# A change to a kernel

A Trainium2 kernel in raw Bass. Each change is traced through the code before it is run; then its result is given, and at the end why.

## The inputs

From the reference program:

~~~python
kernel_name = 'mk_gnn_preln_d2_gnn_r64_2fb2da'
~~~

The reference program's inputs, by name, type and shape:

~~~text
x: float32 [50000, 64]
src: int32 [25000]
dst: int32 [25000]
edge_attr_64: float32 [25000, 64]
L0_gnn_Ws: float32 [4, 64, 256]
L0_gnn_attn_l: float32 [4, 4, 64]
L0_gnn_attn_r: float32 [4, 4, 64]
L0_gnn_gat_bias: float32 [4, 256]
L0_gnn_h_bias: float32 [64]
L1_gnn_W_full: float32 [192, 128]
L1_gnn_b_full: float32 [128]
L1_gnn_bn1_g: float32 [128]
L1_gnn_bn1_b: float32 [128]
L1_gnn_bn2_g: float32 [64]
L1_gnn_bn2_b: float32 [64]
~~~

## The kernel

This version passes the check below. Parts that the changes do not touch are left out, as marked.

~~~python
from contextlib import ExitStack
import concourse.bass as bass
from concourse import mybir
ALU = mybir.AluOpType
ACT = mybir.ActivationFunctionType
F32 = mybir.dt.float32
I32 = mybir.dt.int32
U8 = mybir.dt.uint8
BF16 = mybir.dt.bfloat16
AX_X = mybir.AxisListType.X
P = 128
D = 64
H = 4
L = 4
ROW = D + H
EDGE_W = D + 2 * H
# ... lines 17 to 20 left out
TPG = 4
GE = TPG * P
HALF_E = GE // 2
G = TILES // TPG
EP = TILES * P
# ... lines 26 to 29 left out
NODE_T = 8
GN = NODE_T * P
NODE_T2 = 4
GN2 = NODE_T2 * P
# ... lines 34 to 39 left out
def at(k, back=0):
    return k + (AHEAD + 1 - back)
def pipelined(eng, stages, down=False, lead=4, slots=2):
    for i in range(G + lead):
        for lag, fn in stages:
            k = i - lag
            if 0 <= k < G:
                fn(k, G - 1 - k if down else k, k % slots, k // slots)
# ... lines 48 to 55 left out
def build(nc, x, src, dst, edge_attr, Ws, attn_l, attn_r, gat_bias, h_bias, W_full, b_full,
# ... lines 57 to 59 left out
    LAST_P = (N - (G - 1) * GN) // NODE_T
    LAST_E = E - (G - 1) * GE
    LAST_P2 = (N - (2 * G - 1) * GN2) // NODE_T2
    assert (2 * G - 1) * GN2 + LAST_P2 * NODE_T2 == N and 0 < LAST_P2 <= P
# ... lines 64 to 95 left out
    with top:
        wide = mem(top, "wide", [P, EP + 1])
# ... lines 98 to 100 left out
        ident = mem(top, "ident", [P, P])
# ... lines 102 to 104 left out
        w_row = mem(top, "w_row", [P, L, ROW])
        w_edge = mem(top, "w_edge", [D, L, EDGE_W])
        w_edge_full = mem(top, "w_edge_full", [P, L, EDGE_W])
# ... lines 108 to 110 left out
        w_node = mem(top, "w_node", [D + 1, D])
# ... lines 112 to 134 left out
        bank = [banks[:, n] for n in range(8)]
        by_head = ident[0:Q, 0:Q].rearrange("p (s h) -> p h s", h=H)
# ... lines 137 to 148 left out
        with ExitStack() as st:
            pad_i = mem(st, "pad_i", [1, 512], I32)
            last_keep = mem(st, "last_keep", [1, 4], U8)
            w_raw = wide[:, 1024:2048].rearrange("p (l h o) -> p l h o", l=L, h=H)
            a_raw = wide[:, 2048:4096].rearrange("p (n l o) -> p n l o", n=2, l=L)
            prod = wide[:, 0:L * H * D].rearrange("p (l n) -> p l n", l=L)
# ... lines 155 to 166 left out
            rows_f = wide[0:HALF + 1, 4096:5120].rearrange("p (n a q) -> p n a q", n=4, a=2)
# ... lines 168 to 194 left out
            def _(pool):
# ... lines 196 to 206 left out
                pool.memset(ident[:], 0.0).then_inc(consts_set, 1)
                pool.wait_ge(consts_set, 12)
                pool.affine_select(out=ident[:], in_=ident[:], compare_op=ALU.not_equal, fill=1.0, base=0,
# ... lines 210 to 257 left out
            def _(v):
# ... lines 259 to 307 left out
                link(v.memset(w_row[:], 0.0))
                link(v.memset(w_first[:], 0.0))
                eye = ident[0:D, 0:D].unsqueeze(1).broadcast_to([D, L, D])
                v.tensor_copy(w_row[0:D, :, 0:D], eye).then_inc(dve_step, 1)
                v.tensor_copy(w_row[0:D, 0:L - 1, D:ROW], a_sum[0:D, 0, 1:L]).then_inc(dve_step, 1)
                v.tensor_copy(w_edge[:, :, 0:D], eye).then_inc(dve_step, 1)
                v.tensor_copy(w_edge[:, :, D:D + H], a_sum[0:D, 1]).then_inc(dve_step, 1)
                v.tensor_tensor(w_edge[:, :, D + H:EDGE_W], a_sum[0:D, 0], a_sum[0:D, 1], ALU.add).then_inc(dve_step, 1)
# ... lines 316 to 318 left out
                v.tensor_copy(chain_t[:, 0], ident[0:D, 0:D]).then_inc(dve_step, 1)
# ... lines 320 to 322 left out
                v.memset(w_edge_full[0:D], 0.0).then_inc(full_set, 1)
                v.tensor_copy(w_edge_full[D:P], w_edge[:]).then_inc(full_set, 1)
                v.tensor_copy(w_row[D:P, :, 0:D], w_sum[D:P]).then_inc(dve_step, 1)
                count[0] += 1
                assert count[0] == WEIGHTS_SUMMED, count
                for l in range(L):
# ... lines 329 to 336 left out
                    if l < L - 1:
                        v.tensor_copy(w_row[D:P, l, D:ROW], bank[4][0:D, 0:H]).then_inc(dve_step, 1)
                    else:
                        v.memset(w_row[D:P, l, D:ROW], 0.0).then_inc(dve_step, 1)
# ... lines 341 to 343 left out
                    else:
                        v.tensor_copy(w_node[0:D], bank[4][0:D, 128:128 + D]).then_inc(dve_step, 1)
                        v.tensor_copy(w_node[D:D + 1], bank[4][0:1, 256:256 + D]).then_inc(dve_step, 1)
                        v.tensor_copy(const_row[:], bank[4][:, 384:384 + D]).then_inc(dve_step, 1)
            @block.tensor
            def _(t):
                t.wait_ge(ident_ready, 1)
                for n, src_rows in enumerate((0, 1, 3)):
                    t.wait_ge(dve_step, ROWS_CONVERTED if n == 2 else LISTS_CONVERTED)
                    for a in range(2):
                        last = t.transpose(bank[n][:, a * HALF:(a + 1) * HALF], rows_f[0:HALF, src_rows, a], ident[0:HALF, 0:HALF])
# ... lines 355 to 358 left out
                for l in range(L):
                    t.wait_ge(dve_step, base + 8 * l)
                    t.matmul(bank[3][0:D, 0:D], w_sum[0:D, l], ident[0:D, 0:D], start=True, stop=True)
# ... lines 362 to 364 left out
                    if l < L - 1:
                        t.matmul(bank[4][0:D, 0:H], wsum_t[:, l], w_row[0:D, l, D:ROW], start=True, stop=True)
                    t.matmul(bank[4][0:D, 128:128 + ROW], chain_t[:, l + 1], w_row[0:D, l], start=True, stop=True)
                    t.matmul(bank[4][0:1, 256:256 + ROW], const_h[:, l + 1:l + 2], w_row[0:D, l], start=True, stop=True)
                    of = w_edge[:, l + 1, D + H:] if l < L - 1 else ident[0:D, 0:D]
                    t.matmul(bank[4][:, 384:384 + of.shape[-1]], c_rep[:], of, start=True, stop=True).then_inc(pe_step, 1)
        with ExitStack() as st:
            SLOTS = X_SLOTS
# ... lines 373 to 384 left out
            open_f = wide[0:Q, 44 * GE + 1:44 * GE + 1 + 2 * CE].rearrange("p (n c) -> p n c", n=2)
# ... lines 386 to 416 left out
            def _(sp):
                def load(k, g, s, turn):
                    sp.wait_ge(reached_ready, at(k, back=1))
                    sp.sem_inc(sp_paced, 1)
                    sp.dma_start(sources[:], lanes(src_pad[bass.ds(k * GE, GE)], HALF)).then_inc(sources_in, 16)
                def save_x(k, g, s, turn):
                    sp.wait_ge(gathered[s], turn * (16 * 8) + 16 * 8)
                    sp.sem_inc(sp_paced, 1)
                    sp.dma_start(x_dst.rearrange("p (t f) -> p t f", f=D)[:, bass.ds(k * TPG, TPG)], got[:, s]).then_inc(x_saved[s], 16)
                def save_mid(k, g, s, turn):
                    sp.wait_ge(centered, at(k))
                    sp.sem_inc(sp_paced, 1)
                    sp.dma_start(x_mid.rearrange("p (t f) -> p t f", f=D)[:, bass.ds(k * TPG, TPG)], norm[:, k % 2, :, 1]).then_inc(mid_saved[k % 2], 16)
                def save(k, g, s, turn):
                    sp.wait_ge(rows_ready, at(k))
                    sp.sem_inc(sp_paced, 1)
                    for l in range(L - 1):
                        sp.dma_start(tables[l][0:EP].rearrange("(p t) w -> p t w", p=P)[:, bass.ds(k * TPG, TPG)],
# ... lines 435 to 440 left out
                pipelined(sp, ((0, load_gates), (0, load), (1, save_x), (1, save_mid), (2, save)), slots=SLOTS)
# ... lines 442 to 445 left out
            def _(v):
# ... lines 447 to 450 left out
                def center(k, g, s, turn):
# ... lines 452 to 454 left out
                    v.tensor_reduce(stat[:, h, 0, :, 0], edge[:, bass.ds(k * TPG, TPG), 0:D], AX_X, ALU.add)
# ... lines 456 to 459 left out
                    for n, rows in enumerate((edge[:, bass.ds(k * TPG, TPG), 0:D], got[:, s])):
# ... lines 461 to 466 left out
                def normalize(k, g, s, turn):
# ... lines 468 to 474 left out
                    v.scalar_tensor_tensor(out=edge[:, bass.ds(k * TPG, TPG), 0:D], in0=norm[:, h, :, 0], scalar=1.0, in1=norm[:, h, :, 1],
# ... lines 476 to 481 left out
                def look_up(k, g, s, turn):
                    v.wait_ge(searched, at(k))
                    tiles = bass.ds(k * TPG, TPG)
# ... lines 485 to 495 left out
                def gate_tables(k, g, s, turn):
# ... lines 497 to 502 left out
                    if k == TABLES_AT:
# ... lines 504 to 506 left out
                        link(v.tensor_tensor_scan(out=open_f[:, 0], data0=keep_u[:, 0:CE], data1=keep_u[:, 0:CE], initial=1.0, op0=ALU.mult, op1=ALU.min))
                        link(v.tensor_tensor_scan(out=open_f[:, 1, ::-1], data0=keep_u[:, 1:CE + 1][:, ::-1], data1=keep_u[:, 1:CE + 1][:, ::-1],
# ... lines 509 to 519 left out
                pipelined(v, ((1, center), (0, mark_reached), (1, variance), (1, normalize), (1, look_up), (1, gate_tables)), slots=SLOTS)
            @block.scalar
            def _(s_):
# ... lines 523 to 534 left out
                def take(k, g, s, turn):
                    s_.wait_ge(norm_in_psum, at(k))
                    s_.wait_ge(edges_in_psum, at(k, back=1))
                    s_.activation(norm_t[:], bank[0][:], ACT.Copy).then_inc(norm_t_ready, 1)
                    s_.activation(wide[D:P, bass.ds(k * GE + 1, GE)], bank[0][D:P, :], ACT.Copy).then_inc(wide_ready, 1)
                def edge_out(k, g, s, turn):
                    tiles = bass.ds(k * TPG, TPG)
# ... lines 542 to 544 left out
                    for n in range(2):
                        last = s_.activation(chain_rows[:, :, 2 * n:2 * n + 2].rearrange("p l t w -> p t l w"),
                                             made[:, n, :, 0:CHAIN_W].rearrange("p t (l w) -> p t l w", w=ROW), ACT.Copy)
                    last.then_inc(rows_ready, 1)
                    s_.activation(edge[:, tiles, D:ROW].rearrange("p (b t) h -> p b t h", b=2), made[:, :, :, CHAIN_W:CHAIN_W + H], ACT.Copy)
                    s_.activation(self_logit[:, tiles].rearrange("p (b t) h -> p b t h", b=2), made[:, :, :, CHAIN_W + H:], ACT.Copy).then_inc(logits_ready, 1)
                pipelined(s_, ((1, squares), (1, scales), (2, edge_out), (1, take)), slots=SLOTS)
            @block.tensor
            def _(t_):
                for signal in (norm_in_psum, edges_in_psum, searched):
                    t_.sem_inc(signal, AHEAD)
                def transposes(k, g, s, turn):
                    t_.wait_ge(normed, at(k))
                    t_.wait_ge(wide_ready, at(k, back=1))
                    for t in range(TPG):
                        last = t_.transpose(bank[0][:, t * P:(t + 1) * P], norm[:, k % 2, t].rearrange("p e f -> p (e f)"), ident[:])
# ... lines 561 to 583 left out
                pipelined(t_, ((1, transposes), (0, search), (1, edges), (1, gate_ends)), slots=SLOTS)
        got_mem.close()
        def load_alpha(sp, alpha_of, alpha_in, k):
            for half in range(2):
                heads = alpha_rows.rearrange("(n half) e -> half n e", half=2)[half, :, bass.ds(k * GE, GE)]
                sp.dma_start(alpha_of[k % len(alpha_in)][half * D:(half + 1) * D],
                             heads.unsqueeze(0).broadcast_to([D, 2, GE])).then_inc(alpha_in[k % len(alpha_in)], 16)
        def softmax_weights(l, alpha_of, alpha_in):
            with ExitStack() as st:
# ... lines 593 to 626 left out
                def _(v):
# ... lines 628 to 643 left out
                    def local(gate, op0, op1, start, values):
                        v.tensor_tensor_scan(out=fwd[:], initial=start, data0=gate[:, 0:CE], data1=values, op0=op0, op1=op1).then_inc(scanned, 1)
                        v.tensor_tensor_scan(out=rev[:, ::-1], initial=start, data0=gate[:, 1:CE + 1][:, ::-1], data1=values[:, ::-1],
                                             op0=op0, op1=op1).then_inc(scanned, 1)
                    def chain_ends(n, op0, op1, start):
                        v.wait_ge(ends_t, 2 * n + 2)
                        v.tensor_tensor_scan(out=ends[:, 0], data0=carry_in[:, 2 - 2 * n], data1=bank[0][0:1, 0:Q], initial=start, op0=op0, op1=op1)
                        link(v.tensor_tensor_scan(out=ends[:, 1, ::-1], data0=carry_in[:, 3 - 2 * n, ::-1], data1=bank[1][0:1, 0:Q][:, ::-1],
# ... lines 652 to 682 left out
                def _(s_):
                    for n in range(2):
                        for m in range(2):
                            cols = GE if m == 0 else CE - GE
                            s_.wait_ge(logit_t, 2 * n + m + 1)
                            s_.activation(logit[:, n, m * GE:m * GE + cols], bank[2 * n + m][0:Q, 0:cols], ACT.Copy).then_inc(logit_ready, 1)
# ... lines 689 to 699 left out
                def _(t):
                    for n in range(2):
                        t.wait_ge(leaky_ready, CT * (n + 1))
                        for b in range(CT):
                            last = t.transpose(bank[2 * n + b // 4][0:Q, (b % 4) * P:(b % 4 + 1) * P], leaky[:, n, b], ident[:])
# ... lines 705 to 716 left out
        def messages(l, alpha_of, alpha_in):
            width = ROW if l < L - 1 else D
            first_row = EP if l < L - 1 else N
            with ExitStack() as st:
# ... lines 721 to 725 left out
                keep = mem(st, f"keep_{l}", [D, 2, GE], U8)
# ... lines 727 to 769 left out
                def _(sp):
# ... lines 771 to 776 left out
                    def load(k, g, s, turn):
                        sp.wait_ge(summed, at(k, back=2))
                        sp.sem_inc(sp_paced, 1)
                        sp.dma_start(keep[:, s], lanes(keep_row[bass.ds(g * GE, GE)], D)).then_inc(keep_in[s], 16)
                    def load_x(k, g, s, turn):
                        if last_step:
                            sp.wait_ge(x_added, at(k, back=2))
                            sp.sem_inc(sp_paced, 1)
                            sp.dma_start(x_again[:, s], x_dst.rearrange("p (t f) -> p t f", f=D)[:, bass.ds(g * TPG, TPG)]).then_inc(x_in[s], 16)
                    def save(k, g, s, turn):
                        sp.wait_ge(x_added if last_step else rows_ready, at(k))
                        sp.sem_inc(sp_paced, 1)
                        sp.dma_start(tables[l][first_row:first_row + EP].rearrange("(p t) w -> p t w", p=P)[:, bass.ds(g * TPG, TPG)],
# ... lines 790 to 792 left out
                    pipelined(sp, ((0, next_alpha), (1, load), (4, save), (2, load_x)))
# ... lines 794 to 796 left out
                def _(v):
# ... lines 798 to 807 left out
                    def scan(k, g, s, turn):
# ... lines 809 to 811 left out
                        for half, done in enumerate((half_summed, summed)):
# ... lines 813 to 815 left out
                            v.tensor_tensor_scan(out=wide[0:D, bass.ds(first + 1, HALF_E)], data0=keep[:, s, half * HALF_E:(half + 1) * HALF_E],
                                                 data1=bank[2 + s][half * D:(half + 1) * D, 0:HALF_E], initial=wide[0:D, bass.ds(first, 1)],
                                                 op0=ALU.mult, op1=ALU.add).then_inc(done, 1)
                    def stage(k, g, s, turn):
                        v.wait_ge(rows_in_psum, at(k))
                        v.wait_ge(saved[s], turn * 16 + 32)
                        here = bank[4 + s][:, 0:TPG * width].rearrange("p (t w) -> p t w", w=width)
                        v.tensor_tensor(rows[:, s], here, const_row[:].unsqueeze(1).broadcast_to([P, TPG, D]), ALU.add).then_inc(rows_ready, 1)
# ... lines 824 to 826 left out
                    v.memset(wide[0:D, 0:1], 0.0).then_inc(sp_paced, 1)
                    pipelined(v, ((0, scale), (1, scan)) + (((2, stage),) if last_step else ()))
                @block.scalar
                def _(s_):
# ... lines 831 to 833 left out
                    def twice(k, g, s, turn):
                        s_.wait_ge(source_in_psum, at(k, back=2))
                        s_.activation(source[:, s].rearrange("p t (n f) -> p t n f", n=2),
                                      edge[:, bass.ds(g * TPG, TPG), 0:D].unsqueeze(2).broadcast_to([P, TPG, 2, D]), ACT.Copy).then_inc(source_ready, 1)
                    def stage(k, g, s, turn):
                        s_.wait_ge(rows_in_psum, at(k))
                        s_.wait_ge(saved[s], turn * 16 + 32)
                        s_.sem_inc(act_paced, 1)
                        s_.activation(rows[:, s], bank[4 + s][:, 0:TPG * width].rearrange("p (t w) -> p t w", w=width), ACT.Copy).then_inc(rows_ready, 1)
                    pipelined(s_, ((0, twice),) + (() if last_step else ((3, stage),)))
                @block.tensor
                def _(t_):
                    for signal in (source_in_psum, message_ready, rows_in_psum):
                        t_.sem_inc(signal, AHEAD)
                    def transpose(k, g, s, turn):
                        t_.wait_ge(source_ready, at(k))
                        t_.wait_ge(scaled_ready, at(k, back=2))
                        for t in range(TPG):
                            last = t_.transpose(bank[6 + s][:, t * P:(t + 1) * P], source[:, s, t], ident[:])
                        last.then_inc(source_in_psum, 1)
                    def message(k, g, s, turn):
                        t_.wait_ge(scaled_ready, at(k))
                        t_.wait_ge(summed, at(k, back=2))
                        for pair in range(2):
                            for half in range(2):
                                last = t_.matmul(bank[2 + s][half * D:(half + 1) * D, 0:HALF_E], w_heads[:, l, pair],
                                                 scaled_t[:, s, pair, half * HALF_E:(half + 1) * HALF_E], start=pair == 0, stop=pair == 1)
                        last.then_inc(message_ready, 1)
                    def next_rows(k, g, s, turn):
                        t_.wait_ge(summed, at(k))
                        t_.wait_ge(rows_ready, at(k, back=2))
                        for t in range(TPG):
                            last = t_.matmul(bank[4 + s][:, t * width:(t + 1) * width], wide[:, bass.ds(g * GE + 1 + t * P, P)], w_row[:, l, 0:width],
                                             start=True, stop=True)
                        last.then_inc(rows_in_psum, 1)
# ... lines 869 to 875 stand in the diff
                    return lambda k, g, s, turn: fn(k, g, k % NODE_SLOTS, k // NODE_SLOTS) if k < groups else None
                nodes = mem(st, f"nodes_{l}", [P, NODE_SLOTS, NODE_T2, D])
                x1_out = mem(st, f"x1_out_{l}", [P, 2, NODE_T2, 2 * D])
                n_norm = mem(st, f"n_norm_{l}", [P, NODE_SLOTS, NODE_T2, D + 1])
                n_square = mem(st, f"n_square_{l}", [P, NODE_T2, D])
                n_norm_t = mem(st, f"n_norm_t_{l}", [D + 1, GN2])
                n_stat = mem(st, f"n_stat_{l}", [P, NODE_SLOTS, 3, NODE_T2])
                n_logs = mem(st, f"n_logs_{l}", [P, NODE_T2])
                nodes_in = [sem(st, f"nodes_in_{l}_{s}") for s in range(NODE_SLOTS)]
                x1_saved = [sem(st, f"x1_saved_{l}_{s}") for s in range(2)]
                ones_set = sem(st, f"ones_set_{l}")
                n_summed, n_centered, n_squared, n_summed2, n_logged, n_rstd, n_normed, n_in_psum, n_t_ready, n_out, x1_ready = [
                    sem(st, f"n_{name}_{l}") for name in ("summed", "centered", "squared", "summed2", "logged", "rstd", "normed",
                                                         "in_psum", "t_ready", "out", "x1_ready")]
                keep = mem(st, f"keep_next_{l}", [D, 2, GE], U8)
                h_new = mem(st, f"h_new_{l}", [D, 2, GE])
                keep_in = [sem(st, f"next_in_{l}_{s}") for s in range(SLOTS)]
                gathered = [pool_dma_sem(f"rows_gathered_{l}_{s}") for s in range(SLOTS)]
                through = sem(st, f"through_{l}")
                ended_ready = sem(st, f"ended_ready_{l}")
                spread_out = sem(st, f"spread_{l}")
                wide_ready = sem(st, f"wide_ready_{l}")
                dst_in_psum = sem(st, f"dst_in_psum_{l}")
                self_ready = sem(st, f"self_ready_{l}")
                sp_paced = sem(st, f"sp_paced2_{l}")
                act_paced = sem(st, f"act_paced2_{l}")
                block = st.enter_context(nc.Block(no_gpsimd_drain=True))
                @block.gpsimd
                def _(pool):
                    for k in range(G):
                        g, s = G - 1 - k, k % SLOTS
                        if k >= SLOTS:
                            pool.wait_ge(gathered[s], 16 * TPG * (k // SLOTS))
                            pool.wait_ge(spread_out, at(k, back=SLOTS))
                        for t in range(TPG):
                            at_tile = TPG * g + t
                            pool.indirect_dma_start(
                                out=edge[:, at_tile], out_offset=None, in_=tables[l],
                                in_offset=bass.IndirectOffsetOnAxis(ap=row_of_source[:, at_tile:at_tile + 1], axis=0),
                            ).then_inc(gathered[s], 16)
                @block.sync
                def _(sp):
                    def load(k, g, s, turn):
                        sp.wait_ge(spread_out, at(k, back=2))
                        sp.sem_inc(sp_paced, 1)
                        sp.dma_start(keep[:, s % 2], lanes(keep_row[bass.ds(g * GE + 1, GE)], D)).then_inc(keep_in[s], 16)
                    def load_nodes(k, g, s, turn):
                        used = LAST_P2 if first_group + k == 2 * G - 1 else P
                        sp.wait_ge(x1_ready, k + (AHEAD + 1) - NODE_SLOTS if k >= NODE_SLOTS else 1)
                        sp.sem_inc(sp_paced, 1)
                        sp.dma_start(nodes[0:used, s], x[bass.ds((k + first_group) * GN2, used * NODE_T2)].rearrange("(p j) f -> p j f", j=NODE_T2)).then_inc(nodes_in[s], 16)
                    def save_nodes(k, g, s, turn):
                        used = LAST_P2 if first_group + k == 2 * G - 1 else P
                        sp.wait_ge(x1_ready, at(k))
                        sp.sem_inc(sp_paced, 1)
                        sp.dma_start(tables[L - 1][bass.ds((k + first_group) * GN2, used * NODE_T2)].rearrange("(p j) f -> p j f", j=NODE_T2),
                                     x1_out[0:used, s % 2, :, 0:D]).then_inc(x1_saved[s % 2], 16)
                        sp.dma_start(node_rows[bass.ds((k + first_group) * GN2, used * NODE_T2)].rearrange("(p j) f -> p j f", j=NODE_T2),
                                     x1_out[0:used, s % 2]).then_inc(x1_saved[s % 2], 16)
# ... lines 935 to 941 stand in the diff
                def _(t_):
# ... lines 943 to 973 stand in the diff
                        v.sem_inc(signal, AHEAD)
                    v.memset(h_new[:, 1, 0:1], 0.0).then_inc(sp_paced, 1)
# ... lines 976 to 992 stand in the diff
                        v.tensor_tensor(edge[:, tiles, D:ROW], edge[:, tiles, D:ROW], here[:, :, D:D + H], ALU.add)
                        v.tensor_scalar(self_logit[:, tiles], here[:, :, D + H:], 0.0, None, ALU.add).then_inc(self_ready, 1)
                    def n_sum(k, g, s, turn):
                        v.wait_ge(nodes_in[s], turn * 16 + 16)
                        v.tensor_reduce(n_stat[:, s, 0], nodes[:, s], AX_X, ALU.add).then_inc(n_summed, 1)
                    def n_center(k, g, s, turn):
                        v.wait_ge(n_summed, at(k))
                        v.wait_ge(n_in_psum, k + (AHEAD + 1) - NODE_SLOTS if k >= NODE_SLOTS else 1)
                        v.scalar_tensor_tensor(out=n_norm[:, s, :, 0:D], in0=inner(n_stat[:, s, 0], [P, NODE_T2, D]), scalar=-1.0 / D,
                                               in1=nodes[:, s], op0=ALU.mult, op1=ALU.add).then_inc(n_centered, 1)
                    def n_variance(k, g, s, turn):
                        v.wait_ge(n_squared, at(k))
                        v.tensor_reduce(n_stat[:, s, 1], n_square[:], AX_X, ALU.add).then_inc(n_summed2, 1)
                    def n_normalize(k, g, s, turn):
                        part = n_norm[:, s, :, 0:D]
                        v.wait_ge(n_rstd, at(k))
                        v.scalar_tensor_tensor(out=part, in0=part, scalar=0.0, in1=inner(n_stat[:, s, 2], [P, NODE_T2, D]),
                                               op0=ALU.max, op1=ALU.mult).then_inc(n_normed, 1)
# ... lines 1011 to 1025 stand in the diff
                    def finish(k, g, s, turn):
                        s_.wait_ge(spread_out, at(k))
                        s_.sem_inc(act_paced, 1)
                        s_.activation(wide[D:P, bass.ds(g * GE + 1, GE)], h_new[:, s % 2], ACT.Copy).then_inc(wide_ready, 1)
                    def n_squares(k, g, s, turn):
                        s_.wait_ge(n_centered, at(k))
                        s_.wait_ge(n_summed2, at(k, back=1))
                        s_.activation(n_square[:], n_norm[:, s, :, 0:D], ACT.Square).then_inc(n_squared, 1)
                    def n_scales(k, g, s, turn):
                        s_.wait_ge(n_summed2, at(k))
                        s_.activation(n_logs[:], n_stat[:, s, 1], ACT.Ln, bias=eps[:], scale=1.0 / D).then_inc(n_logged, 1)
                        s_.wait_ge(n_logged, at(k))
                        s_.activation(n_stat[:, s, 2], n_logs[:], ACT.Exp, scale=-0.5).then_inc(n_rstd, 1)
# ... lines 1039 to 1048 stand in the diff
                alpha_of = [mem(st, f"alpha_of_{l}_0", [P, 2, GE])] if l > 0 else []
                alpha_in = [sem(st, f"alpha_in_{l}_{s}") for s in range(alpha_slots)]
                softmax_weights(l, alpha_of, alpha_in)
                release_retired()
                messages(l, alpha_of, alpha_in)
            if l == 0:
                index_mem.close()
            if l < L - 1:
                spread(l)
                retire_signals()
        retire_signals()
        first_mem.close()
        for l in range(L):
            attention_step(l)
        layer_mem.close()
        bn_scale = mem(top, "bn_scale", [P, 2])
        with ExitStack() as st:
            l = L - 1
            keep = mem(st, "keep_last", [D, 2, GE], U8)
            h_new = mem(st, "h_new_last", [D, 2, GE])
            h_full = mem(st, "h_full_last", [D, 4, GE])
            x_again = mem(st, "x_last", [P, 2, TPG, D])
            norm = mem(st, "norm_last", [P, 4, TPG, 2, D])
            square = mem(st, "square_last", [P, TPG * 2 * D])
            norm_t = mem(st, "norm_t_last", [P, 2, GE])
            attr = mem(st, "attr", [P, 2, TPG, D])
            attr_t = mem(st, "attr_t", [P, 2, 2 * P])
            center_of = mem(st, "center_of", [D, D])
            stat = mem(st, "stat_last", [P, 2, 4, 2 * TPG])
            logs = mem(st, "logs_last", [P, 2 * TPG])
            conv_stat = mem(st, "conv_stat", [P, G, 6])
            moments = mem(st, "moments", [P, 4])
            keep_in = [sem(st, f"keep_last_in{s}") for s in range(2)]
            x_in = [sem(st, f"x_last_in{s}") for s in range(2)]
            attr_in = [sem(st, f"attr_in{s}") for s in range(2)]
            gathered = [pool_dma_sem(f"x1_gathered{s}") for s in range(2)]
            through, ended_ready, spread_out, full_ready, full_t, centered, squared, summed2, rstd_ready, \
                norm_ready, norm_in_psum, attr_in_psum, norm_t_ready, conv_ready, conv_kept, conv_counted, mid_taken = [
                    sem(st, f"{name}_last") for name in (
                        "through", "ended_ready", "spread_out", "full_ready", "full_t", "centered", "squared",
# ... lines 1089 to 1100 left out
            def _(pool):
                for k in range(G):
# ... lines 1103 to 1105 left out
                    if k >= 4:
                        pool.wait_ge(spread_out, at(k, back=4))
# ... lines 1108 to 1114 left out
            def _(sp):
                def load(k, g, s, turn):
                    sp.wait_ge(spread_out, at(k, back=2))
                    sp.sem_inc(sp_paced, 1)
                    sp.dma_start(keep[:, s], lanes(keep_row[bass.ds(g * GE + 1, GE)], D)).then_inc(keep_in[s], 16)
                def load_x(k, g, s, turn):
                    sp.wait_ge(full_t, at(k, back=2))
                    sp.sem_inc(sp_paced, 1)
                    sp.dma_start(x_again[:, s], x_mid.rearrange("p (t f) -> p t f", f=D)[:, bass.ds(g * TPG, TPG)]).then_inc(x_in[s], 16)
                def load_attr(k, g, s, turn):
# ... lines 1125 to 1134 left out
                    sp.dma_start(attr[:, s], edge_attr[bass.ds(g * GE, GE)].rearrange("(t p) f -> p t f", p=P)).then_inc(attr_in[s], 16)
                pipelined(sp, ((0, load), (2, load_x), (4, load_attr)), down=True, lead=LEAD)
            @block.tensor
            def _(t_):
                for signal in (through, full_t, norm_in_psum, attr_in_psum, conv_ready):
                    t_.sem_inc(signal, AHEAD)
                t_.wait_ge(center_set, 1)
                def weights(k, g, s, turn):
                    t_.wait_ge(spread_out, at(k, back=2))
                    t_.matmul(bank[s][0:D], w_row[:, l, 0:D], wide[:, bass.ds(g * GE + 1, GE)], start=True, stop=True).then_inc(through, 1)
                def to_edges(k, g, s, turn):
# ... lines 1146 to 1148 left out
                    t_.matmul(bank[2][:, 0:TPG * D], ident[:], x_again[:, s].rearrange("p t f -> p (t f)"), start=True, stop=False)
# ... lines 1150 to 1153 left out
                def transposes(k, g, s, turn):
                    t_.wait_ge(norm_ready, at(k))
                    t_.wait_ge(norm_t_ready, at(k, back=1))
                    for t in range(TPG):
                        last = t_.transpose(bank[4][:, t * P:(t + 1) * P], norm[:, k % 4, t].rearrange("p e f -> p (e f)"), ident[:])
# ... lines 1159 to 1164 left out
                    for a in range(2):
                        last = t_.transpose(bank[3][:, a * P:(a + 1) * P], attr[:, s, 2 * a:2 * a + 2].rearrange("p t f -> p (t f)"), ident[:])
# ... lines 1167 to 1175 left out
                pipelined(t_, ((0, weights), (5, transposes), (6, convolve), (2, to_edges)), down=True, lead=LEAD)
            @block.vector
            def _(v):
                for signal in (ended_ready, spread_out, centered, summed2, norm_ready, conv_counted):
                    v.sem_inc(signal, AHEAD)
                v.memset(h_new[:, 1, 0:1], 0.0).then_inc(sp_paced, 1)
                v.tensor_scalar(center_of[:], ident[0:D, 0:D], -1.0 / D, None, ALU.add).then_inc(center_set, 1)
                v.memset(attr[:], 0.0).then_inc(zeroed, 1)
                def end(k, g, s, turn):
                    v.wait_ge(keep_in[s], turn * 16 + 16)
                    v.wait_ge(through, at(k))
                    v.scalar_tensor_tensor(out=bank[s][0:D], in0=keep[:, s], scalar=0.0, in1=bank[s][0:D],
                                           op0=ALU.is_equal, op1=ALU.mult).then_inc(ended_ready, 1)
                def back(k, g, s, turn):
                    v.wait_ge(ended_ready, at(k))
                    v.wait_ge(spread_out, at(k, back=1))
                    v.wait_ge(full_ready, at(k, back=2))
                    v.tensor_tensor_scan(out=h_new[:, s, ::-1], data0=keep[:, s, ::-1], data1=bank[s][0:D, ::-1],
                                         initial=h_new[:, 1 - s, 0:1], op0=ALU.mult, op1=ALU.add).then_inc(spread_out, 1)
                def center(k, g, s, turn):
                    here = edge[:, bass.ds(g * TPG, TPG), 0:D]
# ... lines 1197 to 1200 left out
                    v.tensor_reduce(total, here, AX_X, ALU.add).then_inc(own, 1)
                    v.wait_ge(own, k + 1)
                    v.scalar_tensor_tensor(out=norm[:, k % 4, :, 0], in0=inner(total, [P, TPG, D]), scalar=-1.0 / D,
                                           in1=here, op0=ALU.mult, op1=ALU.add).then_inc(centered, 1)
# ... lines 1205 to 1212 left out
                def count_in(k, g, s, turn):
                    used = LAST_E if isinstance(k, int) and k == 0 else GE
                    v.wait_ge(conv_kept, at(k))
                    v.sem_inc(sp_paced, 1)
                    v.bn_stats(conv_stat[:, bass.ds(g, 1)].rearrange("p a n -> p (a n)"), bank[5 + s][:, 0:used]).then_inc(conv_counted, 1)
                pipelined(v, ((5, normalize), (1, end), (1, back), (4, variance), (3, center), (7, count_in)), down=True, lead=LEAD)
# ... lines 1219 to 1233 left out
            def _(s_):
                for signal in (full_ready, mid_taken, squared, rstd_ready, norm_t_ready, conv_kept):
                    s_.sem_inc(signal, AHEAD)
                def finish(k, g, s, turn):
                    s_.wait_ge(spread_out, at(k))
                    s_.wait_ge(full_t, at(k, back=4))
                    s_.activation(h_full[:, k % 4], h_new[:, s], ACT.Identity, bias=const_h[:, L:L + 1]).then_inc(full_ready, 1)
                def take_mid(k, g, s, turn):
                    s_.wait_ge(full_t, at(k))
                    s_.wait_ge(norm_in_psum, at(k, back=4))
                    s_.activation(norm[:, k % 4, :, 1], bank[2][:, 0:TPG * D].rearrange("p (t f) -> p t f", f=D), ACT.Copy).then_inc(mid_taken, 1)
# ... lines 1245 to 1254 left out
                def take(k, g, s, turn):
                    s_.wait_ge(norm_in_psum, at(k))
                    s_.wait_ge(conv_ready, at(k, back=2))
                    s_.activation(norm_t[:, s], bank[4][:], ACT.Copy)
                    s_.wait_ge(attr_in_psum, at(k))
                    s_.activation(attr_t[:, s], bank[3][:, 0:2 * P], ACT.Copy).then_inc(norm_t_ready, 1)
                def keep_conv(k, g, s, turn):
                    s_.wait_ge(conv_ready, at(k))
                    s_.sem_inc(act_paced, 1)
                    s_.activation(wide[:, bass.ds(g * GE + 1, GE)], bank[5 + s][:], ACT.Identity, bias=bn_cols[:, 0:1]).then_inc(conv_kept, 1)
                pipelined(s_, ((1, finish), (4, rstd), (3, take_mid), (3, squares), (5, take), (6, keep_conv)), down=True, lead=LEAD)
# ... lines 1266 to 1272 left out
        with ExitStack() as st:
            SLOTS = 4
            keep = mem(st, "keep_conv", [D, SLOTS, GE], U8)
# ... lines 1276 to 1299 left out
            def _(sp):
                def load(k, g, s, turn):
                    sp.wait_ge(counted, at(k, back=4))
                    sp.sem_inc(sp_paced, 1)
                    sp.dma_start(keep[:, s], lanes(keep_row[bass.ds(g * GE, GE)], D)).then_inc(keep_in[s], 16)
                    sp.dma_start(keep_next[:, s], lanes(keep_row[bass.ds(g * GE + 1, GE)], D)).then_inc(keep_in[s], 16)
                def load_x1(k, g, s, turn):
                    sp.wait_ge(rows_free, at(k, back=4))
                    sp.sem_inc(sp_paced, 1)
                    sp.dma_start(rows[:, s, :, 0:D],
                                 tables[L - 1][N:N + EP].rearrange("(p t) w -> p t w", p=P)[:, bass.ds(g * TPG, TPG)]).then_inc(x1_in[s], 16)
                pipelined(sp, ((0, load), (0, load_x1)), lead=3, slots=SLOTS)
# ... lines 1312 to 1330 left out
            def _(s_):
                for signal in (arg_ready, exped, logged, gate_ready, upd_ready):
                    s_.sem_inc(signal, AHEAD)
                def norm1(k, g, s, turn):
                    s_.wait_ge(message_ready, at(k, back=4))
                    s_.sem_inc(act_paced, 1)
                    here = wide[:, bass.ds(g * GE + 1, GE)]
                    s_.activation(arg[:, s], here, ACT.Identity, bias=bn_scale[:, 1:2], scale=bn_scale[:, 0:1])
                    s_.activation(soft[:, s], here, ACT.Abs, bias=bn_scale[:, 1:2], scale=bn_scale[:, 0:1]).then_inc(arg_ready, 1)
# ... lines 1340 to 1349 left out
                def take_updates(k, g, s, turn):
# ... lines 1351 to 1353 left out
                    s_.activation(rows[:, s, :, D:2 * D], bank[s][:, 0:TPG * D].rearrange("p (t f) -> p t f", f=D), ACT.Copy).then_inc(upd_ready, 1)
                pipelined(s_, ((0, norm1), (1, sigmoid), (0, exponential), (0, logarithm), (3, take_updates)), lead=3, slots=SLOTS)
# ... lines 1356 to 1360 left out
            def _(v):
# ... lines 1362 to 1371 left out
                def scan(k, g, s, turn):
# ... lines 1373 to 1375 left out
                    here = bank[4 + s % 2][0:D]
                    v.tensor_tensor_scan(out=here, data0=keep[:, s], data1=here, initial=0.0 if k == 0 else bank[5 - s % 2][0:D, GE - 1:GE],
                                         op0=ALU.mult, op1=ALU.add).then_inc(summed, 1)
                def end(k, g, s, turn):
# ... lines 1380 to 1384 left out
                def count_in(k, g, s, turn):
                    used = LAST_E if isinstance(k, int) and k == G - 1 else GE
                    v.wait_ge(ended, at(k))
                    v.sem_inc(sp_paced, 1)
                    v.bn_stats(upd_stat[:, bass.ds(g, 1)].rearrange("p a n -> p (a n)"), last_sum[:, s, 0:used]).then_inc(counted, 1)
                pipelined(v, ((1, message), (1, scan), (0, larger), (1, end), (1, count_in)), lead=3, slots=SLOTS)
# ... lines 1391 to 1409 left out
                link(v.tensor_copy(center_mat[:], ident[:]))
                link(v.tensor_scalar(center_mat[0:D, 0:D], ident[0:D, 0:D], -1.0 / D, None, ALU.add))
            @block.tensor
            def _(t_):
                t_.sem_inc(upd_in_psum, AHEAD)
                def to_rows(k, g, s, turn):
# ... lines 1416 to 1418 left out
                    for t in range(TPG):
                        last = t_.transpose(bank[s][:, t * D:(t + 1) * D], last_sum[:, s, t * P:(t + 1) * P], ident[0:D, 0:D])
                    last.then_inc(upd_in_psum, 1)
                pipelined(t_, ((1, to_rows),), lead=3, slots=SLOTS)
        with ExitStack() as st:
            SLOTS, OUT_SLOTS, LEAD = 8, 8, 8
# ... lines 1425 to 1428 left out
            nodes = wide[:, 0:SLOTS * NODE_T * 2 * D].rearrange("p (s j w) -> p s j w", s=SLOTS, w=2 * D)
            nodes_t = mem(st, "nodes_t", [P, 2, 2, GE])
            n_norm = mem(st, "n_norm_out", [P, OUT_SLOTS, NODE_T, D])
# ... lines 1432 to 1447 left out
            def _(sp):
                def load(k, g, s, turn):
                    used = LAST_P if isinstance(k, int) and k == G - 1 else P
                    sp.wait_ge(n_ready, ready(k, back=SLOTS))
                    sp.sem_inc(sp_paced, 1)
                    sp.dma_start(nodes[0:used, s], node_rows[bass.ds(k * GN, used * NODE_T)].rearrange("(p j) w -> p j w", j=NODE_T)).then_inc(nodes_in[s], 16)
                def save(k, g, s, turn):
                    used = LAST_P if isinstance(k, int) and k == G - 1 else P
                    sp.wait_ge(n_ready, ready(k))
                    sp.sem_inc(sp_paced, 1)
                    sp.dma_start(out[bass.ds(k * GN, used * NODE_T)].rearrange("(p j) f -> p j f", j=NODE_T), n_soft[0:used, s % OUT_SLOTS]).then_inc(stored[s % OUT_SLOTS], 16)
                for s in range(OUT_SLOTS):
                    sp.sem_inc(stored[s], 16)
                pipelined(sp, ((0, load), (7, save)), lead=LEAD, slots=SLOTS)
# ... lines 1462 to 1464 left out
            def _(t_):
                for signal in (n_in_psum, n_out):
                    t_.sem_inc(signal, AHEAD)
                def transposes(k, g, s, turn):
# ... lines 1469 to 1472 left out
                    for j in range(NODE_T):
                        last = t_.transpose(bank[j // TPG][:, (j % TPG) * P:(j % TPG + 1) * P], nodes[:, s, j], ident[:])
# ... lines 1475 to 1483 left out
                pipelined(t_, ((2, transposes), (3, rows)), lead=LEAD, slots=SLOTS)
            @block.vector
            def _(v):
# ... lines 1487 to 1495 left out
                def normalize(k, g, s, turn):
                    v.wait_ge(n_rstd, at(k))
                    v.scalar_tensor_tensor(out=halves(n_norm[:, s % OUT_SLOTS]), in0=made(k)[:, :, :, 0:D], scalar=0.0,
                                           in1=inner(n_stat[:, s % OUT_SLOTS, 1].rearrange("p (b t) -> p b t", b=2), [P, 2, TPG, D]),
                                           op0=ALU.max, op1=ALU.mult).then_inc(n_normed, 1)
                def argument(k, g, s, turn):
                    v.wait_ge(n_normed, at(k))
                    v.scalar_tensor_tensor(out=halves(n_norm[:, s % OUT_SLOTS]), in0=made(k)[:, :, :, D:2 * D], scalar=LOWEST,
                                           in1=halves(n_norm[:, s % OUT_SLOTS]), op0=ALU.max, op1=ALU.add).then_inc(n_arg, 1)
                def finish(k, g, s, turn):
                    v.wait_ge(n_logged, at(k))
                    v.tensor_tensor(n_soft[:, s % OUT_SLOTS], n_norm[:, s % OUT_SLOTS], n_soft[:, s % OUT_SLOTS], ALU.add).then_inc(n_whole, 1)
                pipelined(v, ((5, normalize), (5, argument), (2, take2), (4, variance), (6, finish)), lead=LEAD, slots=SLOTS)
            @block.gpsimd
            def _(pool):
                pool.sem_inc(n_ready, SLOTS)
                def add_x1(k, g, s, turn):
                    pool.wait_ge(n_whole, at(k))
                    pool.tensor_tensor(n_soft[:, s % OUT_SLOTS], n_soft[:, s % OUT_SLOTS], nodes[:, s, :, 0:D], ALU.add).then_inc(n_ready, 1)
                pipelined(pool, ((6, add_x1),), lead=LEAD, slots=SLOTS)
            @block.scalar
            def _(s_):
# ... lines 1518 to 1532 left out
                def softplus(k, g, s, turn):
                    flat = n_soft[:, s % OUT_SLOTS].rearrange("p t f -> p (t f)")
                    s_.wait_ge(n_arg, at(k))
                    s_.activation(flat, n_norm[:, s % OUT_SLOTS].rearrange("p t f -> p (t f)"), ACT.Exp, scale=-1.0).then_inc(n_exped, 1)
                    s_.wait_ge(n_exped, at(k))
                    s_.activation(flat, flat, ACT.Ln, bias=1.0).then_inc(n_logged, 1)
                pipelined(s_, ((2, take), (3, squares), (4, rstd), (5, softplus)), lead=LEAD, slots=SLOTS)
# ... lines 1540 to 1556 left out
~~~

## The check

Each version is built for the chip and then run in the instruction-level simulator with its race detector on. The run must end, and the outputs must be finite and agree with the reference within bounds. A version can fail by a data race, a semaphore race, a deadlock, NaN or inf, wrong values, a read of memory that it has not written, or a refusal by the build. The simulator fills memory that was never written with NaN and refuses most reads of bytes that still belong to an earlier tile. The race detector takes semaphore waits and drains, with what follows from them, as order. Queue order serves between TensorE's matmuls and transposes, except in the row-tile case below; on another engine it does not order a compute instruction's write after an earlier compute instruction's read, whatever the distance. It also counts as data races, when nothing orders them, two engines on one PSUM bank and 32-partition quadrant, reads included; two matmuls from different row tiles of one tiling mode into one bank and quadrant; and two Pool instructions in which different Q7 cores both read or both write the same 16 partitions, the cores being counted from each operand's start partition. A wait on an engine's compute instruction covers its earlier compute instructions. Most reads of SBUF or PSUM bytes last written under another tensor's name are refused, padding included.

## Change 1, to the kernel above

~~~diff
--- before.py
+++ after.py
@@ -869,7 +869,7 @@
                     pipelined(t_, ((0, transpose), (1, message), (2, next_rows)))
         def spread(l):
             with ExitStack() as st:
-                SLOTS, NODE_SLOTS = 4, 6
+                SLOTS, NODE_SLOTS, BANKS = 4, 9, 3
                 first_group = 2 * G * l // (L - 1)
                 groups = 2 * G * (l + 1) // (L - 1) - first_group
                 def some(fn):
@@ -935,7 +935,7 @@
                     sp.wait_ge(ones_set, 3)
                     for s in range(2):
                         sp.sem_inc(x1_saved[s], 16)
-                    pipelined(sp, ((0, load), (5, some(save_nodes)), (0, some(load_nodes))), down=True, lead=5, slots=SLOTS)
+                    pipelined(sp, ((0, load), (8, some(save_nodes)), (0, some(load_nodes))), down=True, lead=8, slots=SLOTS)
                     for s in range(2):
                         sp.wait_ge(x1_saved[s], 32 * ((groups - s + 1) // 2) + 16)
                 @block.tensor
@@ -943,31 +943,31 @@
                     for signal in (through, dst_in_psum):
                         t_.sem_inc(signal, AHEAD)
                     def weights(k, g, s, turn):
-                        t_.wait_ge(spread_out, at(k, back=2))
-                        t_.matmul(bank[s % 2][0:D], w_row[:, l, 0:D], wide[:, bass.ds(g * GE + 1, GE)], start=True, stop=True).then_inc(through, 1)
+                        t_.wait_ge(spread_out, at(k, back=BANKS))
+                        t_.matmul(bank[k % BANKS][0:D], w_row[:, l, 0:D], wide[:, bass.ds(g * GE + 1, GE)], start=True, stop=True).then_inc(through, 1)
                     def dst_side(k, g, s, turn):
                         t_.wait_ge(wide_ready, at(k))
-                        t_.wait_ge(self_ready, at(k, back=2))
+                        t_.wait_ge(self_ready, at(k, back=BANKS))
                         for t in range(TPG):
                             here = wide[:, g * GE + 1 + t * P:g * GE + 1 + (t + 1) * P]
-                            last = t_.matmul(bank[2 + s % 2][:, t * EDGE_W:(t + 1) * EDGE_W], here, w_edge_full[:, l + 1],
+                            last = t_.matmul(bank[BANKS + k % BANKS][:, t * EDGE_W:(t + 1) * EDGE_W], here, w_edge_full[:, l + 1],
                                              start=True, stop=True)
                         last.then_inc(dst_in_psum, 1)
                     def n_transposes(k, g, s, turn):
                         t_.wait_ge(n_normed, at(k))
                         t_.wait_ge(n_t_ready, at(k, back=1))
                         for j in range(NODE_T2):
-                            last = t_.transpose(bank[4][0:D + 1, j * P:(j + 1) * P], n_norm[:, s, j], ident[:])
+                            last = t_.transpose(bank[6][0:D + 1, j * P:(j + 1) * P], n_norm[:, s, j], ident[:])
                         last.then_inc(n_in_psum, 1)
                     def n_outs(k, g, s, turn):
                         t_.wait_ge(n_t_ready, at(k))
                         t_.wait_ge(x1_ready, at(k, back=2))
                         for j in range(NODE_T2):
-                            last = t_.matmul(bank[5 + k % 2][:, j * D:(j + 1) * D], n_norm_t[:, j * P:(j + 1) * P], w_node[:], start=True, stop=True)
+                            last = t_.matmul(bank[7][:, (k % 2) * NODE_T2 * D + j * D:(k % 2) * NODE_T2 * D + (j + 1) * D], n_norm_t[:, j * P:(j + 1) * P], w_node[:], start=True, stop=True)
                         last.then_inc(n_out, 1)
                     for signal in (n_in_psum, n_out):
                         t_.sem_inc(signal, AHEAD)
-                    pipelined(t_, ((4, some(n_outs)), (0, weights), (3, some(n_transposes)), (2, dst_side)), down=True, slots=SLOTS)
+                    pipelined(t_, ((0, weights), (6, some(n_outs)), (4, some(n_transposes)), (3, dst_side)), down=True, lead=6, slots=SLOTS)
                 @block.vector
                 def _(v):
                     for signal in (ended_ready, spread_out, self_ready):
@@ -976,17 +976,17 @@
                     def end(k, g, s, turn):
                         v.wait_ge(keep_in[s], turn * 16 + 16)
                         v.wait_ge(through, at(k))
-                        v.scalar_tensor_tensor(out=bank[s % 2][0:D], in0=keep[:, s % 2], scalar=0.0, in1=bank[s % 2][0:D],
+                        v.scalar_tensor_tensor(out=bank[k % BANKS][0:D], in0=keep[:, s % 2], scalar=0.0, in1=bank[k % BANKS][0:D],
                                                op0=ALU.is_equal, op1=ALU.mult).then_inc(ended_ready, 1)
                     def back(k, g, s, turn):
                         v.wait_ge(ended_ready, at(k))
                         v.wait_ge(spread_out, at(k, back=1))
                         v.wait_ge(wide_ready, at(k, back=2))
-                        v.tensor_tensor_scan(out=h_new[:, s % 2, ::-1], data0=keep[:, s % 2, ::-1], data1=bank[s % 2][0:D, ::-1],
+                        v.tensor_tensor_scan(out=h_new[:, s % 2, ::-1], data0=keep[:, s % 2, ::-1], data1=bank[k % BANKS][0:D, ::-1],
                                              initial=h_new[:, 1 - s % 2, 0:1], op0=ALU.mult, op1=ALU.add).then_inc(spread_out, 1)
                     def combine(k, g, s, turn):
                         tiles = bass.ds(g * TPG, TPG)
-                        here = bank[2 + s % 2][:, 0:TPG * EDGE_W].rearrange("p (t w) -> p t w", w=EDGE_W)
+                        here = bank[BANKS + k % BANKS][:, 0:TPG * EDGE_W].rearrange("p (t w) -> p t w", w=EDGE_W)
                         v.wait_ge(gathered[s], turn * (16 * TPG) + 16 * TPG)
                         v.wait_ge(dst_in_psum, at(k))
                         v.tensor_tensor(edge[:, tiles, 0:D], edge[:, tiles, 0:D], here[:, :, 0:D], ALU.subtract)
@@ -1011,15 +1011,15 @@
                     def n_finish(k, g, s, turn):
                         v.wait_ge(n_out, at(k))
                         v.wait_ge(x1_saved[k % 2], 32 * (k // 2) + 16)
-                        v.tensor_tensor(x1_out[:, k % 2, :, 0:D], bank[5 + k % 2][:, 0:NODE_T2 * D].rearrange("p (j f) -> p j f", f=D), nodes[:, s], ALU.add).then_inc(x1_ready, 1)
+                        v.tensor_tensor(x1_out[:, k % 2, :, 0:D], bank[7][:, (k % 2) * NODE_T2 * D:(k % 2 + 1) * NODE_T2 * D].rearrange("p (j f) -> p j f", f=D), nodes[:, s], ALU.add).then_inc(x1_ready, 1)
                     for signal in (n_summed, n_centered, n_summed2, n_normed, x1_ready):
                         v.sem_inc(signal, AHEAD)
                     v.memset(n_norm[:], 1.0).then_inc(ones_set, 1)
                     v.memset(nodes[:], 0.0).then_inc(ones_set, 1)
                     v.memset(x1_out[:, :, :, D:2 * D], 0.0).then_inc(ones_set, 1)
                     v.wait_ge(ones_set, 3)
-                    pipelined(v, ((3, some(n_normalize)), (1, end), (5, some(n_finish)), (1, back), (3, combine), (2, some(n_variance)),
-                                  (1, some(n_sum)), (1, some(n_center))), down=True, lead=5, slots=SLOTS)
+                    pipelined(v, ((3, some(n_normalize)), (2, end), (8, some(n_finish)), (2, back), (5, combine), (2, some(n_variance)),
+                                  (1, some(n_sum)), (1, some(n_center))), down=True, lead=8, slots=SLOTS)
                 @block.scalar
                 def _(s_):
                     s_.sem_inc(wide_ready, AHEAD)
@@ -1039,10 +1039,10 @@
                     def n_take(k, g, s, turn):
                         s_.wait_ge(n_in_psum, at(k))
                         s_.wait_ge(n_out, at(k, back=1))
-                        s_.activation(n_norm_t[:], bank[4][0:D + 1, :], ACT.Copy).then_inc(n_t_ready, 1)
+                        s_.activation(n_norm_t[:], bank[6][0:D + 1, :], ACT.Copy).then_inc(n_t_ready, 1)
                     for signal in (n_squared, n_logged, n_rstd, n_t_ready):
                         s_.sem_inc(signal, AHEAD)
-                    pipelined(s_, ((1, finish), (3, some(n_take)), (2, some(n_scales)), (1, some(n_squares))), down=True, slots=SLOTS)
+                    pipelined(s_, ((2, finish), (5, some(n_take)), (2, some(n_scales)), (1, some(n_squares))), down=True, lead=5, slots=SLOTS)
         def attention_step(l):
             with ExitStack() as st:
                 alpha_slots = 3
~~~

### Trace

1. The diff, in order:
 - `NODE_SLOTS` goes 6→9 and `BANKS = 3` is new. This enlarges `nodes`, `n_norm`, `n_stat` and `nodes_in`.
 - Sync: `save_nodes` lag 5→8, lead 8.
 - Tensor: `weights` uses banks 0-2 and `dst_side` banks 3-5, both with back=3. `n_transposes` moves to bank 6. `n_outs` moves from banks 5/6 to the two column halves of bank 7. Lags are now weights 0, n_outs 6, n_transposes 4, dst_side 3.
 - Vector: `end`, `back` and `combine` follow the new banks, and `n_finish` reads half of bank 7. Lags are now end 2, back 2, combine 5, n_finish 8.
 - Scalar: `n_take` reads bank 6. Lags are now finish 2, n_take 5.

2. Slots. `load_nodes(k)` waits x1_ready ≥ k+AHEAD+1-9, which means `n_finish(k-9)`, the last reader of that `nodes` slot, is done. `n_center(k)` waits for n_in_psum of k-9, the last reader of that `n_norm` slot. For k<9 both wait for 1, and the ones memset still fills all of `n_norm`. The three added slots take 3×1024 + 3×1040 + 3×48 bytes, 6336 per partition. The sizes needed for a total are left out.

3. Banks 0-5. `weights(3)` writes bank 0 after spread_out of 0, and `back(0)` is the last access to bank 0. `weights(5)` writes bank 2 after `back(2)`. `dst_side(3)` writes bank 3 after self_ready of 0. That signal comes from the last of combine's reads, and a wait on it covers the earlier ones. The width is 4·72 = 288 columns, inside 512. `keep` and `h_new` stay two deep: load waits for back(k-2), and `back(k)` waits wide_ready of k-2. These close.

4. Bank 6. `n_transposes(k)` waits n_t_ready of k-1, which is `n_take(k-1)`, the only reader. `n_take(k)` waits n_in_psum of k. Closed by those two waits.

5. Is there a cycle? Take iteration j of each engine.
 - Tensor j: `weights(j)` needs back(j-3), vector j-1. `n_outs(j-6)` needs n_take(j-6), scalar j-1, and n_finish(j-8), vector j. `n_transposes(j-4)` needs vector j-1 and n_take(j-5), scalar j, whose need of n_outs(j-6) is met ahead of it in tensor j. `dst_side(j-3)` needs scalar j-1 and combine(j-6), vector j-1.
 - Vector j: `n_normalize(j-3)` needs n_scales(j-3), scalar j-1. `end(j-2)` needs weights(j-2). `n_finish(j-8)` needs n_outs(j-8), tensor j-2. `combine(j-5)` needs dst_side(j-5), tensor j-2.
 - Scalar j: `finish(j-2)` needs back(j-2), vector j. `n_take(j-5)` needs n_out of j-6, tensor j. `n_scales(j-2)` and `n_squares(j-1)` need vector j.
 Vector j needs scalar j-1, tensor j needs vector j, and scalar j needs tensor j. Every edge goes backward or settles within an iteration without closing a loop. Sync j needs back(j-2) and n_finish(j-8), both vector j, and vector j needs only earlier node loads. No deadlock.

6. Bank 7: `n_outs(k)` writes columns (k%2)·256 onward, and `n_finish(k-1)` reads the other 256 columns. The PSUM page of the Trainium skill says two engines on one bank and quadrant collide even at disjoint columns. So every pair n_outs(k) / n_finish(k-1) must be ordered one way. The direct waits are `t_.wait_ge(x1_ready, at(k, back=2))`, which only reaches n_finish(k-2), and `v.wait_ge(n_out, at(k))`, which for n_finish(k-1) only reaches n_outs(k-1). Neither orders the pair.

7. Does an indirect chain order it? n_finish(k-1) sits in vector iteration k+7, after `n_normalize(k+4)` in the same iteration. That waits `n_rstd` of k+4, from n_scales(k+4) in scalar iteration k+6. The scalar list puts `n_take` before `n_scales`, and n_take(k+1) is in that iteration with `s_.wait_ge(n_out, at(k, back=1))`, so n_outs(k) is complete. In the steady part, n_outs(k) precedes n_finish(k-1). Then n_outs(k+1) waits for n_finish(k-1). For k=10: n_normalize(14) → n_scales(14) → n_take(11) → n_outs(10), then n_finish(9). The suspicion closes here, because each reader is fenced from both sides.

8. The chain needs group k+4 to exist. `some` skips a node stage when k ≥ groups, and groups is about 2G/3, so the node stages end before the edge stages. `n_rstd` has no increment for group `groups`. Put groups = M and k = M-1: n_outs(M-1) is in tensor iteration M+5, and n_finish(M-2) in vector iteration M+6, where n_normalize(M+3) is absent.
 What remains ahead of n_finish(M-2):
 - `end(M+4)` waits through of M+4, weights in tensor iteration M+4, before n_outs(M-1).
 - `combine(M)`, iteration M+5, waits dst_side(M), tensor iteration M+3.
 - `back(M+3)` waits wide_ready of M+1, scalar iteration M+3. n_take(M-1) is in scalar M+4 and waits only n_out of M-2.
 - The last n_normalize, of M-1, is in vector iteration M+2 and reaches only n_take(M-4), hence n_outs(M-5).
 - x1_saved reaches save_nodes(M-4). keep_in reaches load(M+4), whose wait is spread_out of M+2.
 None covers n_outs(M-1).

9. The opposite direction, n_outs(M-1) after n_finish(M-2): ahead of it are weights(M+5), waiting back(M+2) in vector iteration M+4; dst_side(M+1), waiting combine(M-2) in vector M+3; n_take(M-1), scalar M+4, whose preceding finish(M+2) waits back(M+2); and x1_ready of M-3, vector M+5. All precede vector iteration M+6. So the write and the read are unordered. The same holds for k = M-4, M-3 and M-2. The old banks 5 and 6 kept the pair apart.

10. Values and legality: each n_outs matmul is start=True and stop=True on its own columns, so clearing bank bits breaks no accumulation. The last half ends at column 512. Vector reads one PSUM operand and `nodes` from SBUF, which is legal. Numbers would be right apart from the collision.

11. Ranking: no deadlock and no slot fault. The fault is bank 7 at the last node groups, where TensorE's write of group k and VectorE's read of group k-1 have no order once n_normalize(k+4) is absent. It belongs to the wait graph and is met already in the first spread. The forecast is a PSUM bank data race.

Verdict before the run: it fails with a data race (chance of passing: 8 in 100).

### Result

The version failed with a data race.

~~~text
RaceCondition: Single-core race (core 0)
WRITE(x1_out_0) without proper synchronization with prior op READ(x1_out_0) that updates x1_saved_0_0 to 192, but this WRITE only waited on x1_saved_0_0 >= 176. The prior op is SDMA packets on HWDGE queue of SP (qSPDynamicHW) engines 0,1,2,3,4,5,6,7,8,9,10,11,12,13,14,15 (#590 on engine 0).
Prior Instruction I-9506 :  SP DMACopy out=[dt.float32@table3_set+294912:[[64, 512], [1, 1], [1, 64]]] in=[dt.float32@x1_out_0_set:[[1024, 128], [128, 4], [1, 64]]] queue=qSPDynamicHW mode=Copy oob_is_err=True cce_op=AluOpType.bypass single_packet=False ant_dge_precooked=False  update:S[x1_saved_0_0]+=16
Current Instruction I-10894 : DVE TensorTensor wait:S[x1_saved_0_0]>=176 out=[dt.float32@x1_out_0_set:[[1024, 128], [128, 4], [1, 64]]] in=[dt.float32@banks_set+3584:[[4096, 128], [1, 256]], dt.float32@nodes_0_set+256:[[2304, 128], [1, 256]]] op=AluOpType.add  update:S[n_x1_ready_0]++1
~~~

## Trying a fix

`some` passes `s = k % NODE_SLOTS`. With 6 slots `s % 2` equalled `k % 2`; `NODE_SLOTS` 9 breaks that at group 9. The prior DMA starts at 294912 = 9·512·64, so it saves group 9: s is 0, and it reads half 0, raising `x1_saved_0_0` from 16+5·32 = 176 to 192. The DVE write has nodes offset 256, slot 1, hence group 10: it waits 32·5+16 = 176, counting only groups 0 to 8. Group 9's result sits in half 1, so the saved data is wrong too. `save_nodes` must take halves and semaphores by `k % 2`, as `n_finish` does; an even slot count would undo the change. Separately, steps 8 and 9 find bank 7 unordered at the tail: `n_finish(k)` must also wait for `n_outs(k+1)`, clipped at the last group.

~~~diff
--- before.py
+++ after.py
@@ -930,7 +930,7 @@
                         sp.sem_inc(sp_paced, 1)
                         sp.dma_start(tables[L - 1][bass.ds((k + first_group) * GN2, used * NODE_T2)].rearrange("(p j) f -> p j f", j=NODE_T2),
-                                     x1_out[0:used, s % 2, :, 0:D]).then_inc(x1_saved[s % 2], 16)
+                                     x1_out[0:used, k % 2, :, 0:D]).then_inc(x1_saved[k % 2], 16)
                         sp.dma_start(node_rows[bass.ds((k + first_group) * GN2, used * NODE_T2)].rearrange("(p j) f -> p j f", j=NODE_T2),
-                                     x1_out[0:used, s % 2]).then_inc(x1_saved[s % 2], 16)
+                                     x1_out[0:used, k % 2]).then_inc(x1_saved[k % 2], 16)
                     sp.wait_ge(ones_set, 3)
                     for s in range(2):
@@ -1010,5 +1010,5 @@
                                                op0=ALU.max, op1=ALU.mult).then_inc(n_normed, 1)
                     def n_finish(k, g, s, turn):
-                        v.wait_ge(n_out, at(k))
+                        v.wait_ge(n_out, at(min(k + 1, groups - 1)))
                         v.wait_ge(x1_saved[k % 2], 32 * (k // 2) + 16)
                         v.tensor_tensor(x1_out[:, k % 2, :, 0:D], bank[7][:, (k % 2) * NODE_T2 * D:(k % 2 + 1) * NODE_T2 * D].rearrange("p (j f) -> p j f", f=D), nodes[:, s], ALU.add).then_inc(x1_ready, 1)
~~~

Saves and writes now share halves and counts, and the final waits match. On bank 7, `n_finish(k)` follows `n_outs(k+1)`, while `n_outs(k+2)` still waits for `n_finish(k)`. The new wait points from vector iteration k+8 to tensor iteration k+7, whose `x1_ready` need is `n_finish(k-1)`, so no cycle forms. Waiting on group k-1 in `n_outs` instead would deadlock through `n_take`. No space is added. Left-out lines and a fault hidden later remain the risk. Chance of passing: 86 in 100.

The patched version passed the check.

The run confirms that the saves by `k % 2` cure the reported race; nothing was run on a chip. The longer `n_finish` wait was not tested alone, so its need rests on the trace. It repeats steady order and gives up only the overlap with the next group's `n_outs` at the tail. "an even slot count would undo the change" is false: 8 slots would still be more than 6.

## Why change 1 failed

The deciding rule is the code's slot arithmetic: parity survives `k % NODE_SLOTS` only for an even count, which protected these lines before. A chip is harmed too: the DMA page of the Trainium skill makes the full completion count the proof that a transfer is done. Later `n_finish(19)` would wait for 304 on `x1_saved[1]`, stuck at 272 until save 19, which waits on it: a hang (not run; `open_f` puts G above 44).

The trace in hindsight. The forecast named the right class by a wrong cause: steps 6 to 9 blamed bank 7, while the message names `x1_out`, between the save of group 9 and the write of group 10. No step tested the parity of `s % 2`.

Step 5 is false: "vector j needs only earlier node loads" omits `n_finish`'s wait on `x1_saved`, and "No deadlock" fails at group 19. Step 8's "x1_saved reaches save_nodes(M-4)" assumes matching parity, which 9 slots break. Step 10's "Numbers would be right apart from the collision" is false: by the code save 9 stores the wrong half. Step 11's "no deadlock and no slot fault" is false for both reasons.

The bank 7 race at the last groups recounts as argued, but no run settles it: the failing run stopped earlier, at group 10, the hang at group 19 would also come before those groups, and the patched version already orders the pair by its longer wait in `n_finish`.

To carry over. With `s = k % n`, `s % m` equals `k % m` for every group only when m divides n. When a slot count n changes, check every buffer or semaphore indexed by `s % m` against its partner indexed by `k % m`, and trace the groups from the first wrap of the slot on.
